# Output stores moved from the sync queue to the scalar engine's DMA queue, with a new placement in the scalar loop and tail

A Trainium2 kernel in raw Bass, reviewed for correctness before it was run.

## The reference

~~~python
import numpy as np
import jax
import jax.numpy as jnp
def _softmax(x, axis=-1):
    return jax.nn.softmax(x, axis=axis)
def _gelu(x):
    return jax.nn.gelu(x, approximate=True)
def _silu(x):
    return jax.nn.silu(x)
def _sigmoid(x):
    return jax.nn.sigmoid(x)
def _layernorm(x, axis=-1, eps=1e-05):
    m = jnp.mean(x, axis=axis, keepdims=True)
    v = jnp.var(x, axis=axis, keepdims=True)
    return (x - m) / jnp.sqrt(v + eps)
def _scatter_add(tgt, idx, src, axis=0):
    return tgt.at[idx].add(src)
def _segment_sum(src, seg, n):
    return jax.ops.segment_sum(src, seg, n)
kernel_name = 'mk_xattn_seq_d1_seqx_r4_10e815'
def setup_inputs(seed: int=0):
    np.random.seed(seed)
    _w = jnp.asarray
    def _rec_inputs():
        import jax
        import jax.numpy as jnp
        _rk = jax.random.key(seed)
        x = -0.0002928 + 1 * jax.random.normal(jax.random.fold_in(_rk, 1), (32, 256, 256), jnp.float32)
        _lenS = 256 - jax.random.randint(jax.random.fold_in(_rk, 7), (32,), 0, max(1, 256 // 4) + 1, jnp.int32)
        _lenS2 = 256 - jax.random.randint(jax.random.fold_in(_rk, 8), (32,), 0, max(1, 256 // 4) + 1, jnp.int32)
        _ctx_1024P = jax.random.normal(jax.random.fold_in(_rk, 11), (32, 16, 256), jnp.float32)
        _ctx_1024c = jax.random.dirichlet(jax.random.fold_in(_rk, 511), 0.3 * jnp.ones((16,), jnp.float32), (32, 256))
        _ctx_1024t = jnp.einsum('bsk,bkd->bsd', _ctx_1024c, _ctx_1024P)
        _ctx_1024t = _ctx_1024t * jax.lax.rsqrt(jnp.mean(jnp.square(_ctx_1024t)) + 1e-12) * 0.953939
        ctx_1024 = -1.39393e-06 + 0.999914 * (_ctx_1024t + 0.3 * jax.random.normal(jax.random.fold_in(_rk, 611), (32, 256, 256), jnp.float32))
        _validS = jnp.arange(256)[None, :] < _lenS[:, None]
        _validS2 = jnp.arange(256)[None, :] < _lenS2[:, None]
        _causal = jnp.tril(jnp.ones((256, 256), dtype=bool))
        mask_BxSxS2_bk1 = jnp.broadcast_to(_validS2[:, None, :], (32, 256, 256))
        return (x, ctx_1024, mask_BxSxS2_bk1)
    x, ctx_1024, mask_BxSxS2_bk1 = _rec_inputs()
    def _L0_xattn_setup():
        import jax, jax.numpy as jnp
        import numpy as np
        B, S, D, H = (2, 512, 256, 16)
        HD = D // H
        EPS = 1e-05
        key = jax.random.key(seed)
        ks = jax.random.split(key, 9)
        q = jax.random.normal(ks[0], (B, S, D), dtype=jnp.float32)
        k = jax.random.normal(ks[1], (B, S, D), dtype=jnp.float32)
        v = jax.random.normal(ks[2], (B, S, D), dtype=jnp.float32)
        sc = 1.0 / np.sqrt(D)
        wq = jax.random.normal(ks[3], (D, D), dtype=jnp.float32) * sc
        wk = jax.random.normal(ks[4], (D, D), dtype=jnp.float32) * sc
        wv = jax.random.normal(ks[5], (D, D), dtype=jnp.float32) * sc
        wo = jax.random.normal(ks[6], (D, D), dtype=jnp.float32) * sc
        gamma = jnp.ones((D,), dtype=jnp.float32)
        beta = jnp.zeros((D,), dtype=jnp.float32)
        causal = ~jnp.tril(jnp.ones((S, S), dtype=bool))
        mask = jnp.broadcast_to(causal, (B, S, S))
        return {'q': q, 'k': k, 'v': v, 'wq': wq, 'wk': wk, 'wv': wv, 'wo': wo, 'gamma': gamma, 'beta': beta, 'mask': mask}
    _L0_xattn_all = _L0_xattn_setup()
    _L0_xattn_in = {k: v for k, v in _L0_xattn_all.items() if k in ('wq', 'wk', 'wv', 'wo', 'gamma', 'beta')}
    del _L0_xattn_all
    return {'x': x, 'ctx_1024': ctx_1024, 'mask_BxSxS2_bk1': mask_BxSxS2_bk1, 'L0_xattn_wq': _L0_xattn_in['wq'], 'L0_xattn_wk': _L0_xattn_in['wk'], 'L0_xattn_wv': _L0_xattn_in['wv'], 'L0_xattn_wo': _L0_xattn_in['wo'], 'L0_xattn_gamma': _L0_xattn_in['gamma'], 'L0_xattn_beta': _L0_xattn_in['beta']}
def reference(x, ctx_1024, mask_BxSxS2_bk1, L0_xattn_wq, L0_xattn_wk, L0_xattn_wv, L0_xattn_wo, L0_xattn_gamma, L0_xattn_beta):
    import jax
    import jax.numpy as jnp
    def _L0_xattn_ref(q, k, v, wq, wk, wv, wo, gamma, beta, mask):
        import jax, jax.numpy as jnp
        import numpy as np
        B, S, D, H = (2, 512, 256, 16)
        HD = D // H
        EPS = 1e-05
        Bq, Lq, _ = q.shape
        Lk = k.shape[1]
        qs = (q @ wq).reshape(Bq, Lq, H, HD).transpose(0, 2, 1, 3)
        ks_ = (k @ wk).reshape(Bq, Lk, H, HD).transpose(0, 2, 1, 3)
        vs = (v @ wv).reshape(Bq, Lk, H, HD).transpose(0, 2, 1, 3)
        scores = jnp.einsum('bhqd,bhkd->bhqk', qs, ks_) / jnp.sqrt(jnp.float32(HD))
        scores = jnp.where(mask[:, None, :, :], -jnp.inf, scores)
        attn_w = jax.nn.softmax(scores, axis=-1)
        attn = jnp.einsum('bhqk,bhkd->bhqd', attn_w, vs)
        attn = attn.transpose(0, 2, 1, 3).reshape(Bq, Lq, H * HD)
        out = attn @ wo + q
        mu = jnp.mean(out, axis=-1, keepdims=True)
        var = jnp.mean((out - mu) ** 2, axis=-1, keepdims=True)
        return (out - mu) / jnp.sqrt(var + EPS) * gamma + beta
    x = _L0_xattn_ref(x, ctx_1024, ctx_1024, L0_xattn_wq, L0_xattn_wk, L0_xattn_wv, L0_xattn_wo, L0_xattn_gamma, L0_xattn_beta, mask_BxSxS2_bk1)
    return x
_drawn_inputs = setup_inputs
def setup_inputs(seed=0):
    import zlib
    import numpy as np
    out = dict(_drawn_inputs(seed))
    spreads = {'L0_xattn_gamma': (1.0, 0.2), 'L0_xattn_beta': (0.0, 0.1)}
    factors = {}
    for name, (base, spread) in spreads.items():
        noise = np.random.default_rng([zlib.crc32(name.encode()), seed]).standard_normal(out[name].shape)
        drawn = base * np.exp(spread * noise) if base else spread * noise
        out[name] = jnp.asarray(drawn.astype(out[name].dtype))
    for name, factor in factors.items():
        out[name] = (out[name] * factor).astype(out[name].dtype)
    return out
~~~

## The kernel before

This version passed the check below.

~~~python
import concourse.bass as bass
from concourse import mybir
from contextlib import ExitStack
F32 = mybir.dt.float32
F32R = mybir.dt.float32r
BF16 = mybir.dt.bfloat16
U8 = mybir.dt.uint8
U16 = mybir.dt.uint16
I32 = mybir.dt.int32
ACT = mybir.ActivationFunctionType
ALU = mybir.AluOpType
AX = mybir.AxisListType
P = 128
BIG = 2.0 ** 100
EPS = 1e-5
N_CONST = 15
UNROLL = 4
class Batch:
    def __init__(self, t, c):
        self.t, self.c = t, c
        self.n = c if isinstance(t, int) and t == 0 else t * UNROLL + c
        self.ring = c % UNROLL
        self.side = c % 2
        self.round = c // UNROLL if isinstance(t, int) else t + c // UNROLL
        self.turn = c // 2 if isinstance(t, int) else t * (UNROLL // 2) + c // 2
    def __add__(self, n):
        return Batch(self.t, self.c + n)
    def __sub__(self, n):
        return Batch(self.t, self.c - n)
    def from_(self, n):
        return self.c >= n
    def exists(self, batches):
        return not isinstance(self.t, int) or self.c < batches
def build(nc, x, ctx_in, mask, wq, wk, wv, wo, gamma, beta, out):
    B, S, D = x.shape
    SK = ctx_in.shape[1]
    H, HD = 16, 16
    SCALE = float(HD) ** -0.5
    QT = S // P
    DT = D // P
    BK = 64
    ALL = SK // BK
    HG = P // HD
    NG = H // HG
    NP = H // 2
    PQ = 32
    LOOKS = 4
    HH = HG // 2
    HALF = [slice(0, BK), slice(BK, P)]
    ctx = ExitStack()
    with ctx:
        def sb(name, shape, dt=F32):
            return ctx.enter_context(nc.sbuf_tensor(name, shape, dt))
        def pb(name, shape, dt=F32):
            return ctx.enter_context(nc.psum_tensor(name, shape, dt))
        def sem(name):
            return ctx.enter_context(nc.semaphore(name))
        ident = sb("ident", [P, P])
        ident_b = sb("ident_b", [P, P], BF16)
        head_rows = sb("head_rows", [P, HG])
        head_of_key = sb("head_of_key", [P, NG, HH, BK])
        zeros = sb("zeros", [P, NG * S])
        ones_pair = sb("ones_pair", [P, PQ])
        half_neg = sb("half_neg", [P, QT])
        neg_one = sb("neg_one", [P, QT])
        wq_in = sb("wq_in", [P, DT, D])
        wk_in = sb("wk_in", [P, DT, D])
        wv_sb = sb("wv_sb", [P, DT, D])
        wo_sb = sb("wo_sb", [P, DT, D])
        gamma_sb = sb("gamma_sb", [P, D])
        beta_sb = sb("beta_sb", [P, D])
        x_in = [sb(f"x_in{n}", [P, QT, D]) for n in range(UNROLL)]
        c_in = sb("c_in", [P, UNROLL * ALL // 2, D])
        m_in = sb("m_in", [P, B * QT, SK], U8)
        mask_b = [sb(f"mask_b{n}", [P, QT, ALL, 2, BK], BF16) for n in range(2)]
        xT = sb("xT", [P, DT, S])
        cT = sb("cT", [P, DT, ALL * BK])
        q_mask = [[sb(f"q_mask{h}{n}", [P, ALL, NG, S], F32R) for n in range(2)] for h in range(2)]
        q_max = [[sb(f"q_max{h}{n}", [P, NG, S], F32R) for n in range(2)] for h in range(2)]
        q_rest = [[sb(f"q_rest{h}{n}", [P, NG, S], F32R) for n in range(2)] for h in range(2)]
        kT_hi = sb("kT_hi", [P, NG, ALL, BK], F32R)
        kT_lo = sb("kT_lo", [P, NG, ALL, BK], F32R)
        k_hi = sb("k_hi", [P, ALL, NG, HG, BK], F32R)
        k_lo = sb("k_lo", [P, ALL, NG, HG, BK], F32R)
        v_pair = sb("v_pair", [P, 2 * ALL, NP, PQ])
        row_max = sb("row_max", [P, ALL, QT * H])
        all_max = sb("all_max", [P, QT * H])
        neg_max = sb("neg_max", [P, QT, 2, BK])
        probs = sb("probs", [P, NP, S])
        sums = sb("sums", [P, NG * S])
        recips = sb("recips", [P, NG * S])
        attn_raw = sb("attn_raw", [P, NG * S])
        attn = sb("attn", [P, NG * S])
        z = [sb(f"z{n}", [P, QT, D]) for n in range(2)]
        stats = sb("stats", [P, QT, 6])
        moments = [sb(f"moments{n}", [P, QT, 2]) for n in range(2)]
        var_eps = [sb(f"var_eps{n}", [P, QT]) for n in range(2)]
        rstd = [sb(f"rstd{n}", [P, QT]) for n in range(2)]
        mu_rstd = [sb(f"mu_rstd{n}", [P, QT]) for n in range(2)]
        shift = [sb(f"shift{n}", [P, QT]) for n in range(2)]
        zn = [sb(f"zn{n}", [P, QT, D]) for n in range(2)]
        zg = sb("zg", [P, QT, D])
        y = [sb(f"y{n}", [P, QT, D]) for n in range(2)]
        least = sb("least", [P, LOOKS])
        least_row = sb("least_row", [P, 1])
        least_all = sb("least_all", [1, 1])
        one_block = sb("one_block", [1, 1], I32)
        sc = pb("sc", [P, NP * S])
        p_x = pb("p_x", [P, 512])
        p_q = pb("p_q", [P, 512])
        p_y = pb("p_y", [P, 512])
        p_k = pb("p_k", [P, 512])
        mask_ps = p_q[:, :].bitcast(BF16)
        s_const = sem("s_const")
        s_const_r = sem("s_const_r")
        s_weights = sem("s_weights")
        s_affine = sem("s_affine")
        s_mask_in = [sem(f"s_mask_in{n}") for n in range(LOOKS)]
        s_look = sem("s_look")
        s_look_turned = sem("s_look_turned")
        s_one_block = sem("s_one_block")
        s_x_loaded = [sem(f"s_x_loaded{n}") for n in range(UNROLL)]
        class Way:
            def __init__(self, name, blocks):
                def sem_(what):
                    return sem(f"{name}_{what}")
                self.KB = blocks
                self.K0 = SK - blocks * BK
                self.TILES = (blocks + 1) // 2
                self.PB = 2 * self.TILES // blocks
                self.c_loaded = [sem_(f"c_loaded{n}") for n in range(UNROLL)]
                self.mask = sem_("mask")
                self.x_turned = sem_("x_turned")
                self.c_turned = sem_("c_turned")
                self.m_turned = sem_("m_turned")
                self.x_copied = sem_("x_copied")
                self.c_copied = sem_("c_copied")
                self.m_copied = sem_("m_copied")
                self.k_proj = sem_("k_proj")
                self.q_proj = sem_("q_proj")
                self.v_proj = sem_("v_proj")
                self.k_rounded = sem_("k_rounded")
                self.k_copied = sem_("k_copied")
                self.k_hi_spread = sem_("k_hi_spread")
                self.k_lo_spread = sem_("k_lo_spread")
                self.q_rounded = sem_("q_rounded")
                self.q_copied = sem_("q_copied")
                self.q_rest = sem_("q_rest")
                self.v_copied = sem_("v_copied")
                self.max_mm = sem_("max_mm")
                self.max_red = sem_("max_red")
                self.all_max = sem_("all_max")
                self.neg_max = sem_("neg_max")
                self.max_turned = sem_("max_turned")
                self.max_copied = [sem_(f"max_copied{n}") for n in range(2)]
                self.score = [sem_(f"score{n}") for n in range(2)]
                self.exp = [sem_(f"exp{n}") for n in range(2)]
                self.sums = sem_("sums")
                self.pv = sem_("pv")
                self.sums_copied = sem_("sums_copied")
                self.pv_copied = sem_("pv_copied")
                self.recip = sem_("recip")
                self.attn = sem_("attn")
                self.out_mm = sem_("out_mm")
                self.z = sem_("z")
                self.stats = sem_("stats")
                self.moments = sem_("moments")
                self.var = sem_("var")
                self.rstd = sem_("rstd")
                self.mu_rstd = sem_("mu_rstd")
                self.shift = sem_("shift")
                self.zn = sem_("zn")
                self.zg = sem_("zg")
                self.y = sem_("y")
                self.stored = [sem_(f"stored{n}") for n in range(2)]
            def leads(self, b):
                return self.PB == 1 or b.side == 0
            def tiles(self, b):
                return (b.n if self.PB == 1 else b.turn) + 1
            def tile(self, b):
                return b.ring * self.TILES // self.PB
            def blk(self, b, kb):
                return b.side if self.PB == 2 else kb
        last_block, all_blocks = Way("last", 1), Way("all", ALL)
        block = ctx.enter_context(nc.Block())
        def slots(eng, slot):
            for i in range(UNROLL):
                slot(Batch(0, i))
            with eng.Fori(0, B // UNROLL - 2) as t:
                for u in range(UNROLL):
                    slot(Batch(t, UNROLL + u))
            for i in range(B - UNROLL, B):
                slot(Batch(0, i))
        def take_way(eng, program):
            eng.wait_ge(s_one_block, 1)
            found = eng.value_load(one_block[0:1, 0:1], min_val=0, max_val=1)
            with eng.If(found != 0):
                program(last_block)
            with eng.Else():
                program(all_blocks)
        @block.sync
        def _(sp):
            x_v = x.rearrange("b (p t) d -> b p t d", t=QT)
            o_v = out.rearrange("b (p t) d -> b p t d", t=QT)
            def load_x(b):
                sp.dma_start(x_in[b.ring][:, :, :],
                             x_v[bass.ds(b.n, 1), :, :, :].squeeze(0)).then_inc(s_x_loaded[b.ring], 16)
            for to, d in ((wq_in, wq), (wk_in, wk), (wv_sb, wv), (wo_sb, wo)):
                sp.dma_start(to[:, :, :], d.rearrange("(t p) n -> p t n", p=P)).then_inc(s_weights, 16)
            for i in range(UNROLL):
                load_x(Batch(0, i))
            def program(w):
                c_v = ctx_in.rearrange("(m n) (t p) d -> m n p t d", n=w.PB, p=P)
                def load_ctx(b):
                    if b.from_(UNROLL):
                        sp.wait_ge(w.c_turned, w.tiles(b) - UNROLL // w.PB)
                    for n in range(w.PB):
                        rows = HALF[n] if w.PB == 2 else slice(0, P)
                        sp.dma_start(c_in[rows, w.tile(b):w.tile(b) + w.TILES, :],
                                     c_v[bass.ds(w.tiles(b) - 1, 1), n, (BK if w.PB == 2 else 0):, w.K0 // P:, :]
                                     .squeeze(0)).then_inc(w.c_loaded[b.ring], 16)
                def store(b):
                    sp.wait_ge(w.y, b.n + 1)
                    sp.dma_start(o_v[bass.ds(b.n, 1), :, :, :].squeeze(0),
                                 y[b.side][:, :, :]).then_inc(w.stored[b.side], 16)
                def slot(i):
                    if w.leads(i):
                        load_ctx(i)
                    if i.from_(UNROLL):
                        sp.wait_ge(w.z, i.n - (UNROLL - 1))
                        load_x(i)
                    if i.from_(UNROLL):
                        store(i - UNROLL)
                slots(sp, slot)
                for b in range(B - UNROLL, B):
                    store(Batch(0, b))
                for n in range(2):
                    sp.wait_ge(w.stored[n], 16 * (B // 2))
            take_way(sp, program)
        @block.gpsimd
        def _(pool):
            made = [0]
            def step(ins):
                made[0] += 1
                ins.then_inc(s_const, 1)
                pool.wait_ge(s_const, made[0])
            step(pool.memset(ident[:, :], 0.0))
            step(pool.affine_select(out=ident[:, :], in_=ident[:, :], compare_op=ALU.not_equal, fill=1.0, base=0,
                                    pattern=[[-1, P]], channel_multiplier=1))
            step(pool.memset(head_rows[:, :], 1.0))
            step(pool.affine_select(out=head_rows[:, :], in_=head_rows[:, :], compare_op=ALU.is_ge, fill=0.0, base=0,
                                    pattern=[[-HD, HG]], channel_multiplier=1))
            step(pool.affine_select(out=head_rows[:, :], in_=head_rows[:, :], compare_op=ALU.is_ge, fill=0.0,
                                    base=HD - 1, pattern=[[HD, HG]], channel_multiplier=-1))
            step(pool.memset(head_of_key[:, :, :, :], 0.0))
            for half in range(2):
                v = head_of_key[(1 - half) * BK:(1 - half) * BK + H, :, :, :]
                step(pool.affine_select(out=v, in_=v, compare_op=ALU.not_equal, fill=1.0, base=-half * HH,
                                        pattern=[[-HG, NG], [-1, HH], [0, BK]], channel_multiplier=1))
            step(pool.memset(zeros[:, :], 0.0))
            step(pool.memset(ones_pair[:, :], 0.0))
            for half in range(2):
                step(pool.memset(ones_pair[half * BK:(half + 1) * BK, half * HD:(half + 1) * HD], 1.0))
            step(pool.memset(half_neg[:, :], -0.5))
            step(pool.memset(neg_one[:, :], -1.0))
            step(pool.memset(v_pair[:, :, :, :], 0.0))
            pool.wait_ge(s_affine, 32)
            def program(w):
                KB = w.KB
                def spread(b, kT, to, copied, spread_):
                    pool.wait_ge(copied, w.tiles(b))
                    if b.from_(w.PB):
                        pool.wait_ge(w.exp[1], (b.n + 1 - w.PB) * KB)
                    for kb in range(KB):
                        n = w.blk(b, kb)
                        for half in range(2):
                            r, heads = HALF[half], slice(half * HH, (half + 1) * HH)
                            last = pool.tensor_tensor(
                                to[r, n, :, heads, :],
                                kT[r, :, n, :].bitcast(F32).unsqueeze(2).to_broadcast([BK, NG, HH, BK]),
                                head_rows[r, heads].unsqueeze(1).unsqueeze(3).to_broadcast([BK, NG, HH, BK]),
                                ALU.mult)
                            if half == 1:
                                last.then_inc(spread_, 1)
                                pool.wait_ge(spread_, b.n * KB + (kb + 1))
                def spread_hi(b):
                    spread(b, kT_hi, k_hi, w.k_rounded, w.k_hi_spread)
                def spread_lo(b):
                    spread(b, kT_lo, k_lo, w.k_copied, w.k_lo_spread)
                def quotients(b):
                    pool.wait_ge(w.recip, b.n + 1)
                    if b.from_(1):
                        pool.wait_ge(w.out_mm, b.n)
                    pool.wait_ge(w.pv_copied, b.n + 1)
                    pool.tensor_tensor(attn[:, :], attn_raw[:, :], recips[:, :], ALU.mult).then_inc(w.attn, 1)
                    pool.wait_ge(w.attn, b.n + 1)
                def scales(b):
                    m = b.side
                    pool.wait_ge(w.var, b.n + 1)
                    if b.from_(2):
                        pool.wait_ge(w.zn, b.n - 1)
                    pool.tensor_tensor(rstd[m][:, :], var_eps[m][:, :], half_neg[:, :], ALU.pow).then_inc(w.rstd, 1)
                    pool.wait_ge(w.rstd, b.n + 1)
                    pool.tensor_tensor(mu_rstd[m][:, :], moments[m][:, :, 0], rstd[m][:, :],
                                       ALU.mult).then_inc(w.mu_rstd, 1)
                    pool.wait_ge(w.mu_rstd, b.n + 1)
                    pool.tensor_tensor(shift[m][:, :], mu_rstd[m][:, :], neg_one[:, :], ALU.mult).then_inc(w.shift, 1)
                    pool.wait_ge(w.shift, b.n + 1)
                def affine(b):
                    m = b.side
                    pool.wait_ge(w.zn, b.n + 1)
                    pool.tensor_tensor(zg[:, :, :], zn[m][:, :, :],
                                       gamma_sb[:, :].unsqueeze(1).to_broadcast([P, QT, D]),
                                       ALU.mult).then_inc(w.zg, 1)
                    pool.wait_ge(w.zg, b.n + 1)
                    if b.from_(2):
                        pool.wait_ge(w.stored[m], b.turn * 16)
                    pool.tensor_tensor(y[m][:, :, :], zg[:, :, :],
                                       beta_sb[:, :].unsqueeze(1).to_broadcast([P, QT, D]),
                                       ALU.add).then_inc(w.y, 1)
                spread_hi(Batch(0, 0))
                spread_lo(Batch(0, 0))
                def slot(i):
                    more = (i + 1).exists(B)
                    if more:
                        spread_hi(i + 1)
                    if i.from_(3):
                        affine(i - 3)
                    if i.from_(1):
                        quotients(i - 1)
                    if more:
                        spread_lo(i + 1)
                    if i.from_(2):
                        scales(i - 2)
                slots(pool, slot)
                affine(Batch(0, B - 3))
                quotients(Batch(0, B - 1))
                for b in range(B - 2, B):
                    scales(Batch(0, b))
                    affine(Batch(0, b))
            take_way(pool, program)
        @block.scalar
        def _(act):
            m_v = mask.rearrange("b (p t) k -> p b t k", t=QT)
            for n in range(LOOKS):
                r = slice(n * B // LOOKS, (n + 1) * B // LOOKS)
                act.dma_start(m_in[:, r.start * QT:r.stop * QT, :].rearrange("p (b t) k -> p b t k", t=QT),
                              m_v[:, r, :, :]).then_inc(s_mask_in[n], 16)
            act.dma_start(gamma_sb[:, :], gamma.partition_broadcast(P)).then_inc(s_affine, 16)
            act.dma_start(beta_sb[:, :], beta.partition_broadcast(P)).then_inc(s_affine, 16)
            for n in range(LOOKS):
                act.wait_ge(s_mask_in[n], 16)
            def program(w):
                KB = w.KB
                def mask_addend(b):
                    for t in range(QT):
                        last = act.activation(
                            mask_b[b.side][:, t, 0:KB, :, :],
                            m_in[:, bass.ds(b.n * QT + t, 1), w.K0:].squeeze(1).rearrange("p (k c) -> p k c", k=KB)
                            .unsqueeze(2).to_broadcast([P, KB, 2, BK]), ACT.Copy, scale=-BIG)
                    last.then_inc(w.mask, 1)
                def copies(b):
                    act.wait_ge(w.x_turned, b.n + 1)
                    act.activation(xT[:, :, :], p_x[:, :].rearrange("p (t s) -> p t s", t=DT),
                                   ACT.Copy).then_inc(w.x_copied, 1)
                    if w.leads(b):
                        act.wait_ge(w.c_turned, w.tiles(b))
                        act.activation(cT[:, :, 0:w.TILES * P],
                                       p_k[:, 0:DT * w.TILES * P].rearrange("p (t c) -> p t c", t=DT),
                                       ACT.Copy).then_inc(w.c_copied, 1)
                    act.wait_ge(w.m_turned, b.n + 1)
                    for half in range(2):
                        r = HALF[1 - half]
                        for g in range(NG):
                            last = act.activation(q_mask[half][b.side][r, 0:KB, g, :],
                                                  mask_ps[r, 0:KB * S].rearrange("p (k s) -> p k s", k=KB), ACT.Copy)
                    last.then_inc(w.m_copied, 1)
                def round_q(b):
                    act.wait_ge(w.q_proj, b.n + 1)
                    for half in range(2):
                        r = HALF[half]
                        for kb in range(KB):
                            last = act.activation(q_mask[half][b.side][r, kb, :, :],
                                                  p_q[r, :].rearrange("p (g s) -> p g s", g=NG), ACT.Copy)
                    last.then_inc(w.q_rounded, 1)
                def copy_q(b):
                    act.wait_ge(w.q_rounded, b.n + 1)
                    for half in range(2):
                        r = HALF[half]
                        last = act.activation(q_max[half][b.side][r, :, :],
                                              q_mask[half][b.side][r, 0, :, :].bitcast(F32), ACT.Copy)
                    last.then_inc(w.q_copied, 1)
                def max_rows(b):
                    act.wait_ge(w.max_turned, b.n + 1)
                    act.activation(q_max[0][b.side][BK:BK + H, :, :],
                                   p_x[BK:BK + H, 0:S].unsqueeze(1).to_broadcast([H, NG, S]),
                                   ACT.Copy).then_inc(w.max_copied[0], 1)
                def exps(b, kb):
                    half = NP // 2
                    for a in range(2):
                        act.wait_ge(w.score[a], b.n * KB + (kb + 1))
                        act.activation(
                            probs[:, a * half:(a + 1) * half, :],
                            sc[:, a * half * S:(a + 1) * half * S].rearrange("p (j s) -> p j s", j=half),
                            ACT.Exp, scale=SCALE).then_inc(w.exp[a], 1)
                def attn_copies(b):
                    act.wait_ge(w.sums, b.n + 1)
                    if b.from_(1):
                        act.wait_ge(w.attn, b.n)
                    act.activation(sums[:, :], p_x[:, :], ACT.Copy).then_inc(w.sums_copied, 1)
                    act.wait_ge(w.pv, (b.n + 1) * KB)
                    act.activation(attn_raw[:, :], p_k[:, :], ACT.Copy).then_inc(w.pv_copied, 1)
                def normalise(b):
                    m = b.side
                    act.wait_ge(w.shift, b.n + 1)
                    if b.from_(2):
                        act.wait_ge(w.zg, b.n - 1)
                    for t in range(QT):
                        last = act.activation(zn[m][:, t, :], z[m][:, t, :], ACT.Identity, bias=shift[m][:, t:t + 1],
                                              scale=rstd[m][:, t:t + 1])
                    last.then_inc(w.zn, 1)
                mask_addend(Batch(0, 0))
                mask_addend(Batch(0, 1))
                copies(Batch(0, 0))
                round_q(Batch(0, 0))
                copy_q(Batch(0, 0))
                def slot(i):
                    more = (i + 1).exists(B)
                    if more:
                        copies(i + 1)
                    if i.from_(3):
                        normalise(i - 3)
                    max_rows(i)
                    if more:
                        round_q(i + 1)
                    exps(i, 0)
                    if more:
                        copy_q(i + 1)
                    if (i + 2).exists(B):
                        mask_addend(i + 2)
                    for kb in range(1, KB):
                        exps(i, kb)
                    attn_copies(i)
                slots(act, slot)
                for b in range(B - 3, B):
                    normalise(Batch(0, b))
            take_way(act, program)
        @block.vector
        def _(dve):
            dve.wait_ge(s_const, N_CONST)
            dve.tensor_copy(ident_b[:, :], ident[:, :])
            for half in range(2):
                r, heads = HALF[1 - half], slice(half * HH, (half + 1) * HH)
                for n in range(ALL):
                    dve.tensor_copy(k_hi[r, n, :, heads, :],
                                    ident[r, r].unsqueeze(1).unsqueeze(2).to_broadcast([BK, NG, HH, BK]))
                    dve.tensor_copy(k_lo[r, n, :, heads, :], head_of_key[r, :, :, :])
            for n in range(2):
                for half in range(2):
                    r = HALF[1 - half]
                    dve.tensor_copy(q_max[half][n][r, :, :], zeros[r, :].rearrange("p (g s) -> p g s", g=NG))
                    dve.tensor_copy(q_rest[half][n][r, :, :],
                                    zeros[r, :].rearrange("p (g s) -> p g s", g=NG))
            last = dve.tensor_copy(neg_max[:, :, :, :], zeros[:, 0:QT * P].rearrange("p (q n c) -> p q n c", q=QT, n=2))
            last.then_inc(s_const_r, 1)
            for n in range(LOOKS):
                r = slice(n * B * QT // LOOKS, (n + 1) * B * QT // LOOKS)
                dve.wait_ge(s_mask_in[n], 16)
                dve.tensor_reduce(least[:, n:n + 1], m_in[:, r, 0:SK - BK].bitcast(U16), AX.XY,
                                  ALU.min).then_inc(s_look, 1)
            dve.wait_ge(s_look, LOOKS)
            dve.tensor_reduce(least_row[:, :], least[:, :], AX.X, ALU.min).then_inc(s_look, 1)
            dve.wait_ge(s_look_turned, 1)
            dve.tensor_reduce(least_all[:, :], p_q[0:1, 0:P], AX.X, ALU.min).then_inc(s_look, 1)
            dve.wait_ge(s_look, LOOKS + 2)
            dve.tensor_scalar(one_block[:, :], least_all[:, :], 257.0, None, ALU.is_ge).then_inc(s_one_block, 1)
            def program(w):
                KB = w.KB
                def k_copies(b):
                    dve.wait_ge(w.k_proj, w.tiles(b))
                    if b.from_(1):
                        dve.wait_ge(w.k_lo_spread, b.n * KB)
                    n = 2 * w.TILES
                    ps = p_k[:, 0:NG * n * BK].rearrange("p (g k c) -> p g k c", g=NG, k=n)
                    hi, lo = kT_hi[:, :, 0:n, :], kT_lo[:, :, 0:n, :]
                    dve.tensor_copy(hi, ps).then_inc(w.k_rounded, 1)
                    dve.wait_ge(w.k_rounded, w.tiles(b))
                    dve.tensor_tensor(lo, ps, hi.bitcast(F32), ALU.subtract).then_inc(w.k_copied, 1)
                def q_rests(b):
                    dve.wait_ge(w.q_rounded, b.n + 1)
                    for half in range(2):
                        r = HALF[half]
                        last = dve.tensor_tensor(q_rest[half][b.side][r, :, :],
                                                 p_q[r, :].rearrange("p (g s) -> p g s", g=NG),
                                                 q_mask[half][b.side][r, 0, :, :].bitcast(F32), ALU.subtract)
                    last.then_inc(w.q_rest, 1)
                def v_copies(b):
                    dve.wait_ge(w.v_proj, w.tiles(b))
                    if w.PB == 2 and b.from_(4):
                        dve.wait_ge(w.pv, b.n - 2)
                    for t in range(w.TILES):
                        for n in range(2):
                            to = b.ring + n if w.PB == 2 else b.side * ALL + 2 * t + n
                            for half in range(2):
                                last = dve.tensor_copy(
                                    v_pair[HALF[half], to, :, half * HD:(half + 1) * HD],
                                    p_y[HALF[n], t * D:(t + 1) * D]
                                    .rearrange("p (j h d) -> p j h d", h=2, d=HD)[:, :, half, :])
                    last.then_inc(w.v_copied, 1)
                def maxima(b):
                    for kb in range(KB):
                        dve.wait_ge(w.max_mm, b.n * KB + (kb + 1))
                        dve.tensor_reduce(row_max[:, kb, :], sc[:, :].rearrange("p (r c) -> p r c", c=BK), AX.X,
                                          ALU.max).then_inc(w.max_red, 1)
                    dve.wait_ge(w.max_red, (b.n + 1) * KB)
                    if KB > 1:
                        dve.tensor_reduce(all_max[:, :], row_max[:, :, :].rearrange("p k r -> p r k"), AX.X,
                                          ALU.max).then_inc(w.all_max, 1)
                        dve.wait_ge(w.all_max, b.n + 1)
                    dve.tensor_scalar(neg_max[:, :, :, 0:H],
                                      (all_max[:, :] if KB > 1 else row_max[:, 0, :])
                                      .rearrange("p (q h) -> p q h", h=H).unsqueeze(2).to_broadcast([P, QT, 2, H]),
                                      -BIG / 2, -1.0, ALU.max, ALU.mult).then_inc(w.neg_max, 1)
                def max_rows(b):
                    dve.wait_ge(w.max_turned, b.n + 1)
                    dve.tensor_copy(q_max[1][b.side][0:H, :, :],
                                    p_x[0:H, 0:S].unsqueeze(1).to_broadcast([H, NG, S])).then_inc(w.max_copied[1], 1)
                def residual(b):
                    dve.wait_ge(w.out_mm, b.n + 1)
                    if b.from_(2):
                        dve.wait_ge(w.zn, b.n - 1)
                    dve.tensor_tensor(z[b.side][:, :, :], p_y[:, :].rearrange("p (t d) -> p t d", t=QT),
                                      x_in[b.ring][:, :, :], ALU.add).then_inc(w.z, 1)
                def reciprocals(b):
                    dve.wait_ge(w.sums_copied, b.n + 1)
                    if b.from_(1):
                        dve.wait_ge(w.attn, b.n)
                    dve.reciprocal(recips[:, :], sums[:, :]).then_inc(w.recip, 1)
                def statistics(b):
                    dve.wait_ge(w.z, b.n + 1)
                    for t in range(QT):
                        last = dve.bn_stats(stats[:, t, :], z[b.side][:, t, :])
                    last.then_inc(w.stats, 1)
                def variance_waits(b):
                    dve.wait_ge(w.stats, b.n + 1)
                    if b.from_(2):
                        dve.wait_ge(w.shift, b.n - 1)
                def variance(b):
                    m = b.side
                    for t in range(QT):
                        last = dve.bn_aggr(moments[m][:, t, :], stats[:, t, :])
                    last.then_inc(w.moments, 1)
                    dve.wait_ge(w.moments, b.n + 1)
                    dve.tensor_scalar(var_eps[m][:, :], moments[m][:, :, 1], EPS, None, ALU.add).then_inc(w.var, 1)
                k_copies(Batch(0, 0))
                q_rests(Batch(0, 0))
                v_copies(Batch(0, 0))
                maxima(Batch(0, 0))
                def slot(i):
                    more = (i + 1).exists(B)
                    if more and w.leads(i + 1):
                        k_copies(i + 1)
                    max_rows(i)
                    if i.from_(2):
                        residual(i - 2)
                        statistics(i - 2)
                        variance_waits(i - 2)
                    if i.from_(1):
                        reciprocals(i - 1)
                    if i.from_(2):
                        variance(i - 2)
                    if more:
                        q_rests(i + 1)
                        if w.leads(i + 1):
                            v_copies(i + 1)
                        maxima(i + 1)
                slots(dve, slot)
                for b in (Batch(0, B - 2), Batch(0, B - 1)):
                    if b.c == B - 1:
                        reciprocals(b)
                    residual(b)
                    statistics(b)
                    variance_waits(b)
                    variance(b)
            take_way(dve, program)
        @block.tensor
        def _(pe):
            pe.wait_ge(s_const, N_CONST)
            pe.wait_ge(s_const_r, 1)
            pe.wait_ge(s_look, LOOKS + 1)
            pe.transpose(p_q[0:1, 0:P], least_row[:, :], ident[:, :]).then_inc(s_look_turned, 1)
            pe.wait_ge(s_weights, 64)
            def program(w):
                KB, TK = w.KB, w.TILES * P
                def turn(b):
                    n = b.ring
                    pe.wait_ge(s_x_loaded[n], (b.round + 1) * 16)
                    if w.leads(b):
                        pe.wait_ge(w.c_loaded[n], (b.round + 1) * (16 * w.PB))
                    pe.wait_ge(w.mask, b.n + 1)
                    if b.from_(1):
                        pe.wait_ge(w.q_rest, b.n)
                    if b.from_(2):
                        pe.wait_ge(w.sums_copied, b.n - 1)
                    for t in range(DT):
                        for q in range(QT):
                            last = pe.transpose(p_x[:, t * S + q * P:t * S + (q + 1) * P],
                                                x_in[n][:, q, t * P:(t + 1) * P], ident[:, :])
                    last.then_inc(w.x_turned, 1)
                    if w.leads(b):
                        if b.from_(2):
                            pe.wait_ge(w.pv_copied, b.n - 1)
                        for t in range(DT):
                            for k in range(w.TILES):
                                last = pe.transpose(p_k[:, t * TK + k * P:t * TK + (k + 1) * P],
                                                    c_in[:, w.tile(b) + k, t * P:(t + 1) * P], ident[:, :])
                        last.then_inc(w.c_turned, 1)
                    for kb in range(KB):
                        for q in range(QT):
                            last = pe.transpose(mask_ps[:, kb * S + q * P:kb * S + (q + 1) * P],
                                                mask_b[b.side][:, q, kb, :, :], ident_b[:, :])
                    last.then_inc(w.m_turned, 1)
                def project_k(b):
                    pe.wait_ge(w.c_copied, w.tiles(b))
                    for g in range(NG):
                        for t in range(DT):
                            last = pe.matmul(p_k[:, g * TK:(g + 1) * TK], wk_in[:, t, g * P:(g + 1) * P],
                                             cT[:, t, 0:TK], start=(t == 0), stop=(t == DT - 1))
                    last.then_inc(w.k_proj, 1)
                def project_q(b):
                    pe.wait_ge(w.m_copied, b.n + 1)
                    pe.wait_ge(w.x_copied, b.n + 1)
                    for g in range(NG):
                        for t in range(DT):
                            last = pe.matmul(p_q[:, g * S:(g + 1) * S], wq_in[:, t, g * P:(g + 1) * P], xT[:, t, :],
                                             start=(t == 0), stop=(t == DT - 1))
                    last.then_inc(w.q_proj, 1)
                def project_v(b):
                    if b.from_(3):
                        pe.wait_ge(w.z, b.n - 2)
                    for k in range(w.TILES):
                        for t in range(DT):
                            last = pe.matmul(p_y[:, k * D:(k + 1) * D], cT[:, t, k * P:(k + 1) * P], wv_sb[:, t, :],
                                             start=(t == 0), stop=(t == DT - 1))
                    last.then_inc(w.v_proj, 1)
                def max_scores(b):
                    pe.wait_ge(w.m_copied, b.n + 1)
                    pe.wait_ge(w.q_rounded, b.n + 1)
                    pe.wait_ge(w.k_hi_spread, (b.n + 1) * KB)
                    if b.from_(1):
                        pe.wait_ge(w.exp[1], b.n * KB)
                    for kb in range(KB):
                        if kb:
                            pe.wait_ge(w.max_red, b.n * KB + kb)
                        n = w.blk(b, kb)
                        for q in range(QT):
                            for g in range(NG):
                                for half in range(2):
                                    c = (q * NG + g) * HG + half * HH
                                    last = pe.matmul(sc[:, c * BK:(c + HH) * BK],
                                                     q_mask[half][b.side][:, kb, g, q * P:(q + 1) * P],
                                                     k_hi[:, n, g, half * HH:(half + 1) * HH, :],
                                                     start=True, stop=True)
                        last.then_inc(w.max_mm, 1)
                def turn_max(b):
                    pe.wait_ge(w.neg_max, b.n + 1)
                    if (b + 1).exists(B):
                        pe.wait_ge(w.x_copied, b.n + 2)
                    else:
                        pe.wait_ge(w.sums_copied, B - 1)
                    for q in range(QT):
                        last = pe.transpose(p_x[:, q * P:(q + 1) * P], neg_max[:, q, :, :], ident[:, :])
                    last.then_inc(w.max_turned, 1)
                def scores(b, kb):
                    m, n = b.side, w.blk(b, kb)
                    if kb == 0:
                        pe.wait_ge(w.max_copied[0], b.n + 1)
                        pe.wait_ge(w.max_copied[1], b.n + 1)
                        pe.wait_ge(w.k_lo_spread, (b.n + 1) * KB)
                        pe.wait_ge(w.q_copied, b.n + 1)
                        pe.wait_ge(w.q_rest, b.n + 1)
                    else:
                        pe.wait_ge(w.exp[1], b.n * KB + kb)
                    for j in range(NP):
                        to = sc[:, j * S:(j + 1) * S]
                        g, c = j // (NP // NG), j % (NP // NG)
                        half = 2 * c // HH
                        hi, lo = (k[:, n, g, 2 * c:2 * c + 2, :] for k in (k_hi, k_lo))
                        pe.matmul(to, hi, q_mask[half][m][:, kb, g, :], start=True, stop=False)
                        pe.matmul(to, hi, q_rest[half][m][:, g, :], start=False, stop=False)
                        last = pe.matmul(to, lo, q_max[half][m][:, g, :], start=False, stop=True)
                        if j % (NP // 2) == NP // 2 - 1:
                            last.then_inc(w.score[j // (NP // 2)], 1)
                def weigh(b, kb):
                    if kb == 0:
                        pe.wait_ge(w.v_copied, w.tiles(b))
                        if (b + 1).exists(B):
                            if w.leads(b + 1):
                                pe.wait_ge(w.k_copied, w.tiles(b + 1))
                            elif b.from_(1):
                                pe.wait_ge(w.pv_copied, b.n)
                        else:
                            pe.wait_ge(w.pv_copied, B - 1)
                    v = b.ring if w.PB == 2 else b.side * ALL + kb
                    for g in range(NG):
                        pe.wait_ge(w.exp[g], b.n * KB + (kb + 1))
                        for to, left in ((p_x, None), (p_k, v_pair)):
                            for c in range(NP // NG):
                                j = g * (NP // NG) + c
                                last = pe.matmul(to[c * PQ:(c + 1) * PQ, g * S:(g + 1) * S],
                                                 ones_pair[:, :] if left is None else left[:, v, j, :],
                                                 probs[:, j, :], start=(kb == 0 and g == 0), stop=(kb == KB - 1),
                                                 skip_group_check=True)
                            if left is None and g == NG - 1 and kb == KB - 1:
                                last.then_inc(w.sums, 1)
                    last.then_inc(w.pv, 1)
                def out_project(b):
                    pe.wait_ge(w.attn, b.n + 1)
                    if (b + 2).exists(B):
                        pe.wait_ge(w.v_copied, w.tiles(b + 2))
                    for q in range(QT):
                        for g in range(NG):
                            last = pe.matmul(p_y[:, q * D:(q + 1) * D], attn[:, g * S + q * P:g * S + (q + 1) * P],
                                             wo_sb[:, g, :], start=(g == 0), stop=(g == NG - 1))
                    last.then_inc(w.out_mm, 1)
                def project(b):
                    project_k(b)
                    project_q(b)
                    project_v(b)
                turn(Batch(0, 0))
                project(Batch(0, 0))
                max_scores(Batch(0, 0))
                def slot(i):
                    more = (i + 1).exists(B)
                    if more:
                        turn(i + 1)
                    if i.from_(2):
                        out_project(i - 2)
                    if more and w.leads(i + 1):
                        project_k(i + 1)
                    turn_max(i)
                    if more:
                        project_q(i + 1)
                    scores(i, 0)
                    if more and w.leads(i + 1):
                        project_v(i + 1)
                    weigh(i, 0)
                    for kb in range(1, KB):
                        scores(i, kb)
                        weigh(i, kb)
                    if more:
                        max_scores(i + 1)
                slots(pe, slot)
                out_project(Batch(0, B - 2))
                pe.wait_ge(w.z, B - 1)
                out_project(Batch(0, B - 1))
            take_way(pe, program)
_INS = ['x', 'ctx_1024', 'mask_BxSxS2_bk1', 'L0_xattn_wq', 'L0_xattn_wk', 'L0_xattn_wv', 'L0_xattn_wo',
        'L0_xattn_gamma', 'L0_xattn_beta']
def kernel(**inputs):
    import numpy as np
    import concourse.bacc as bacc
    from concourse.bass_utils import run_bass_kernel_spmd
    nc = bacc.Bacc("TRN2", target_bir_lowering=False, num_devices=1)
    arrays, args = {}, []
    for name in _INS:
        a = np.ascontiguousarray(inputs[name])
        arrays[name] = a
        args.append(nc.dram_tensor(name, a.shape, mybir.dt.from_np(a.dtype), kind="ExternalInput").ap())
    shape = inputs['x'].shape
    out = nc.dram_tensor("out", shape, F32, kind="ExternalOutput").ap()
    build(nc, *args, out)
    r = run_bass_kernel_spmd(nc, [arrays], core_ids=[0])
    return r.results[0]["out"]
~~~

## The change

The result stores leave the sync engine, so that its stream only prefetches `x` and context tiles and never waits for a finished batch. The scalar engine now issues each store four slots after its batch's own slot, just after `normalise(i - 3)`, where its wait on `w.y` should already be met. After the loop, batch `B - UNROLL` is stored before the last normalisations, the other three are stored after them, and the scalar engine waits for both `stored` semaphores.

~~~diff
--- before.py
+++ after.py
@@ -200,9 +200,8 @@
                 program(all_blocks)
         @block.sync
         def _(sp):
             x_v = x.rearrange("b (p t) d -> b p t d", t=QT)
-            o_v = out.rearrange("b (p t) d -> b p t d", t=QT)
             def load_x(b):
                 sp.dma_start(x_in[b.ring][:, :, :],
                              x_v[bass.ds(b.n, 1), :, :, :].squeeze(0)).then_inc(s_x_loaded[b.ring], 16)
             for to, d in ((wq_in, wq), (wk_in, wk), (wv_sb, wv), (wo_sb, wo)):
@@ -218,25 +217,15 @@
                         rows = HALF[n] if w.PB == 2 else slice(0, P)
                         sp.dma_start(c_in[rows, w.tile(b):w.tile(b) + w.TILES, :],
                                      c_v[bass.ds(w.tiles(b) - 1, 1), n, (BK if w.PB == 2 else 0):, w.K0 // P:, :]
                                      .squeeze(0)).then_inc(w.c_loaded[b.ring], 16)
-                def store(b):
-                    sp.wait_ge(w.y, b.n + 1)
-                    sp.dma_start(o_v[bass.ds(b.n, 1), :, :, :].squeeze(0),
-                                 y[b.side][:, :, :]).then_inc(w.stored[b.side], 16)
                 def slot(i):
                     if w.leads(i):
                         load_ctx(i)
                     if i.from_(UNROLL):
                         sp.wait_ge(w.z, i.n - (UNROLL - 1))
                         load_x(i)
-                    if i.from_(UNROLL):
-                        store(i - UNROLL)
                 slots(sp, slot)
-                for b in range(B - UNROLL, B):
-                    store(Batch(0, b))
-                for n in range(2):
-                    sp.wait_ge(w.stored[n], 16 * (B // 2))
             take_way(sp, program)
         @block.gpsimd
         def _(pool):
             made = [0]
@@ -340,8 +329,9 @@
                     affine(Batch(0, b))
             take_way(pool, program)
         @block.scalar
         def _(act):
+            o_v = out.rearrange("b (p t) d -> b p t d", t=QT)
             m_v = mask.rearrange("b (p t) k -> p b t k", t=QT)
             for n in range(LOOKS):
                 r = slice(n * B // LOOKS, (n + 1) * B // LOOKS)
                 act.dma_start(m_in[:, r.start * QT:r.stop * QT, :].rearrange("p (b t) k -> p b t k", t=QT),
@@ -418,8 +408,12 @@
                     for t in range(QT):
                         last = act.activation(zn[m][:, t, :], z[m][:, t, :], ACT.Identity, bias=shift[m][:, t:t + 1],
                                               scale=rstd[m][:, t:t + 1])
                     last.then_inc(w.zn, 1)
+                def store(b):
+                    act.wait_ge(w.y, b.n + 1)
+                    act.dma_start(o_v[bass.ds(b.n, 1), :, :, :].squeeze(0),
+                                  y[b.side][:, :, :]).then_inc(w.stored[b.side], 16)
                 mask_addend(Batch(0, 0))
                 mask_addend(Batch(0, 1))
                 copies(Batch(0, 0))
                 round_q(Batch(0, 0))
@@ -429,8 +423,10 @@
                     if more:
                         copies(i + 1)
                     if i.from_(3):
                         normalise(i - 3)
+                    if i.from_(UNROLL):
+                        store(i - UNROLL)
                     max_rows(i)
                     if more:
                         round_q(i + 1)
                     exps(i, 0)
@@ -441,10 +437,15 @@
                     for kb in range(1, KB):
                         exps(i, kb)
                     attn_copies(i)
                 slots(act, slot)
+                store(Batch(0, B - UNROLL))
                 for b in range(B - 3, B):
                     normalise(Batch(0, b))
+                for b in range(B - 3, B):
+                    store(Batch(0, b))
+                for n in range(2):
+                    act.wait_ge(w.stored[n], 16 * (B // 2))
             take_way(act, program)
         @block.vector
         def _(dve):
             dve.wait_ge(s_const, N_CONST)
~~~

## The check

The check is the build for the chip, then a run in the instruction-level simulator with its race detector on. The run must end, and the outputs must be finite and agree with the reference within bounds. The ways it can end:

A. it passes
B. a data race: two accesses to the same memory (SBUF, PSUM or DRAM) that nothing orders, a PSUM bank conflict among them
C. a semaphore race: a wait that different increments can meet, or an increment or clear that is not ordered with a wait and can change what the wait sees
D. deadlock or hang: instructions wait on each other for ever, whether the build finds the cycle, the simulator stops, or the run times out
E. NaN or inf turns up in an output or on the way
F. wrong values: finite, but they differ from the reference by more than the check allows
G. a read of memory that was never written or still holds another tile's data, or an access out of bounds
H. the build refuses the kernel: no space, an operand or instruction that the hardware rules do not allow, or a check of the builder such as low-precision accumulation
I. the chip stops the program with an error

## The review, before the run

Only the issuer and position of the stores change. The risks are a cycle through ACT, reuse of `y`, the `stored` counts, and any ordering SP lost.

**Steady-state cycle.** In ACT slot i, `store(i - UNROLL)` waits for `w.y >= i-3`, which `affine(i-4)` in Pool slot i-1 supplies.
- That affine needs `w.zn >= i-3`, from `normalise(i-4)` in ACT slot i-1.
- It needs `w.stored[m]` to cover store(i-6), issued in ACT slot i-2.
- `spread_hi(i)` precedes it and needs at most `w.exp[1] >= i*KB`, from ACT slot i-1. It also needs `k_rounded`, which traces to `copies(i)` in ACT slot i-1.

Nothing reaches forward into ACT slot i. The preceding `normalise(i-3)` already waits for `w.shift >= i-2`. That comes from `scales(i-3)`, later in the same Pool slot than `affine(i-4)`, so the store adds no new dependency on Pool.

**Tail, B = 32.** This place deserves the least trust, because Pool needs stores that ACT now issues among its own waits.
- ACT slot 31 runs normalise(28), then store(27).
- Store(28) needs y>=29. Pool slot 31 supplies it from affine(28), which needs zn>=29 and stored[0]>=224 (through store 26). Both are available.
- Normalise(29) needs shift>=30, from scales(29) in Pool slot 31.
- Affine(29) needs zn>=30 and stored[1]>=224, ending with store(27). Both are available.
- Normalise(30) needs shift>=31, from scales(30) after affine(29) and quotients(31). Those quotients wait on attn_copies(31), which ACT has already run, and on out_mm>=31.
- Affine(30) needs stored[0]>=240, so store(28) must precede normalise(31). `store(Batch(0, B - UNROLL))` does.
- Normalise(31) needs shift>=32, after affine(30).
- Affine(31) needs stored[1]>=240, which store(29) supplies right after normalise(31). Store(29) needs only y>=30. Store(30) and store(31) follow with y>=31 and y>=32.

No cycle was found.

**`y` buffers.** Pool writes them and the DMA reads them. `act.wait_ge(w.y, b.n + 1)` orders the read, and `pool.wait_ge(w.stored[m], b.turn * 16)` orders the rewrite two batches later. Moving the queue preserves both edges.

**`stored` counts.** The Fori loop covers i = 4..27 and stores 0..23. The static slots store 24..27 and the tail 28..31. Each side gets 16 stores, 256 increments, matching `16 * (B // 2)`. Store(b+2) needs y(b+2), which Pool produces only after waiting for store(b). One DMA per semaphore is in flight, so no wait can be met by mixed partial increments. The DMA page of the Trainium skill says only the full 16 means that all data landed, and each wait uses full multiples.

**What SP lost.** SP no longer waits on `w.y`, so it may run ahead.
- `load_x(i)` still waits for `w.z >= i-3`. Residual(i-4) is the last reader of that `x_in` ring slot, and its `out_mm` wait puts PE's transposes earlier.
- `load_ctx` still waits on `c_turned`: `n-3` for four ring slots of two tiles each, or `turn-1` for two paired tiles. PE waits on `c_loaded` before turning, so loads of different rounds sharing a semaphore stay separated.

No load relied on the store wait.

**Termination.** ACT now waits for both final store counts. PE consumes every load, so SP may finish early.

**Build.** `o_v` is rebuilt in the scalar function and `store` is defined before use. A plain fp32 copy is legal on ACT's hardware descriptor queue. The register offset `bass.ds(b.n, 1)` uses ACT's own loop value, as `mask_addend` already does. `Batch(t, u)` gives n = 4t+u and the right side. Some residual risk lies in register use on ACT.

**Numerics and initialisation.** No arithmetic, layout or PSUM access changes. The output rows and `y[b.side]` are the same.

Chances: A 93%, B 1.5%, C 1%, D 2%, E 0.2%, F 0.5%, G 0.3%, H 1.2%, I 0.3%.

Forecast: A.

## The result

The version failed with a data race.

~~~text
RaceCondition: Single-core race (core 0)
WRITE(y1) without proper synchronization with prior op READ(y1) that updates last_stored1 to 32, but this WRITE only waited on last_stored1 >= 16. The prior op is SDMA packets on HWDGE queue of Activation (qActDynamicHW) engines 0,1,2,3,4,5,6,7,8,9,10,11,12,13,14,15 (#9 on engine 0).
Prior Instruction I-1640 : ACT DMACopy out=[dt.float32@out_set:R[Activation_tmp_1638][[512, 128], [1, 512]], R64[Activation_bcreg1_lo:Activation_bcreg1_hi]] in=[dt.float32@y1_set:[[512, 128], [1, 512]], R64[Activation_bcreg1_lo:Activation_bcreg1_hi]] queue=qActDynamicHW mode=Copy oob_is_err=True cce_op=AluOpType.bypass single_packet=False ant_dge_precooked=True  update:S[last_stored1]+=16
Current Instruction I-402 :  PL TensorTensor wait:S[last_zg]>=R[Pool_tmp_397] out=[dt.float32@y1_set:[[512, 128], [1, 512]]] in=[dt.float32@zg_set:[[512, 128], [1, 512]], dt.float32@beta_sb_set:[[256, 128], [0, 2], [1, 256]]] op=AluOpType.add  update:S[last_y]++1
~~~

## The repair

A later version passed the same check. Against the failing version:

~~~diff
--- before.py
+++ after.py
@@ -15,6 +15,7 @@
 EPS = 1e-5
 N_CONST = 15
 UNROLL = 4
+PEEL = 6
 class Batch:
     def __init__(self, t, c):
         self.t, self.c = t, c
@@ -184,12 +185,13 @@
         last_block, all_blocks = Way("last", 1), Way("all", ALL)
         block = ctx.enter_context(nc.Block())
         def slots(eng, slot):
-            for i in range(UNROLL):
+            loops = (B - PEEL - 2) // UNROLL
+            for i in range(PEEL):
                 slot(Batch(0, i))
-            with eng.Fori(0, B // UNROLL - 2) as t:
+            with eng.Fori(0, loops) as t:
                 for u in range(UNROLL):
-                    slot(Batch(t, UNROLL + u))
-            for i in range(B - UNROLL, B):
+                    slot(Batch(t, PEEL + u))
+            for i in range(PEEL + loops * UNROLL, B):
                 slot(Batch(0, i))
         def take_way(eng, program):
             eng.wait_ge(s_one_block, 1)
@@ -201,6 +203,7 @@
         @block.sync
         def _(sp):
             x_v = x.rearrange("b (p t) d -> b p t d", t=QT)
+            o_v = out.rearrange("b (p t) d -> b p t d", t=QT)
             def load_x(b):
                 sp.dma_start(x_in[b.ring][:, :, :],
                              x_v[bass.ds(b.n, 1), :, :, :].squeeze(0)).then_inc(s_x_loaded[b.ring], 16)
@@ -218,13 +221,23 @@
                         sp.dma_start(c_in[rows, w.tile(b):w.tile(b) + w.TILES, :],
                                      c_v[bass.ds(w.tiles(b) - 1, 1), n, (BK if w.PB == 2 else 0):, w.K0 // P:, :]
                                      .squeeze(0)).then_inc(w.c_loaded[b.ring], 16)
+                def store(b):
+                    sp.wait_ge(w.y, b.n + 1)
+                    sp.dma_start(o_v[bass.ds(b.n, 1), :, :, :].squeeze(0),
+                                 y[b.side][:, :, :]).then_inc(w.stored[b.side], 16)
                 def slot(i):
                     if w.leads(i):
                         load_ctx(i)
                     if i.from_(UNROLL):
                         sp.wait_ge(w.z, i.n - (UNROLL - 1))
                         load_x(i)
+                    if i.from_(UNROLL + 1):
+                        store(i - (UNROLL + 1))
                 slots(sp, slot)
+                for b in range(B - UNROLL - 1, B):
+                    store(Batch(0, b))
+                for n in range(2):
+                    sp.wait_ge(w.stored[n], 16 * (B // 2))
             take_way(sp, program)
         @block.gpsimd
         def _(pool):
@@ -330,7 +343,6 @@
             take_way(pool, program)
         @block.scalar
         def _(act):
-            o_v = out.rearrange("b (p t) d -> b p t d", t=QT)
             m_v = mask.rearrange("b (p t) k -> p b t k", t=QT)
             for n in range(LOOKS):
                 r = slice(n * B // LOOKS, (n + 1) * B // LOOKS)
@@ -409,10 +421,6 @@
                         last = act.activation(zn[m][:, t, :], z[m][:, t, :], ACT.Identity, bias=shift[m][:, t:t + 1],
                                               scale=rstd[m][:, t:t + 1])
                     last.then_inc(w.zn, 1)
-                def store(b):
-                    act.wait_ge(w.y, b.n + 1)
-                    act.dma_start(o_v[bass.ds(b.n, 1), :, :, :].squeeze(0),
-                                  y[b.side][:, :, :]).then_inc(w.stored[b.side], 16)
                 mask_addend(Batch(0, 0))
                 mask_addend(Batch(0, 1))
                 copies(Batch(0, 0))
@@ -424,8 +432,6 @@
                         copies(i + 1)
                     if i.from_(3):
                         normalise(i - 3)
-                    if i.from_(UNROLL):
-                        store(i - UNROLL)
                     max_rows(i)
                     if more:
                         round_q(i + 1)
@@ -438,13 +444,8 @@
                         exps(i, kb)
                     attn_copies(i)
                 slots(act, slot)
-                store(Batch(0, B - UNROLL))
                 for b in range(B - 3, B):
                     normalise(Batch(0, b))
-                for b in range(B - 3, B):
-                    store(Batch(0, b))
-                for n in range(2):
-                    act.wait_ge(w.stored[n], 16 * (B // 2))
             take_way(act, program)
         @block.vector
         def _(dve):
~~~

## Which parts matter

Each of these was run through the same check:

- only the part of the repair at lines 18 to 18 (from `class Batch:`) of the failing version: failed with a data race, as before
- only the part of the repair at lines 221 to 221 (from `def slot(i):`) of the failing version: failed with a data race, as before
- only the part of the repair at lines 427 to 447 (from `if i.from_(UNROLL):`) of the failing version: deadlocked ("DeadlockException: Deadlock detected! / simulate(): machine quiescent with 21 timeline(s) still parked — deadlock: /   core 0 I-1553: parked on SemWait { wait: SyncWait { sync_type: semaphore, id: 153, ant_name: Some("last_attn"), wait_mode: sem_ge_reg, wait_value: None, wait_reg: Some("Activation_tmp_1467") }, receive_overhead_ns: 8 }")
- the repair without its part at lines 227 to 333 (from `slots(sp, slot)`) of the failing version: deadlocked ("DeadlockException: Deadlock detected! / simulate(): machine quiescent with 21 timeline(s) still parked — deadlock: /   core 0 I-1512: parked on SemWait { wait: SyncWait { sync_type: semaphore, id: 153, ant_name: Some("last_attn"), wait_mode: sem_ge_imm, wait_value: Some(5), wait_reg: None }, receive_overhead_ns: 8 }")
- the repair without its part at lines 412 to 415 (from `def store(b):`) of the failing version: passed the check

## Why

The rewrite of `y` has a guard that is left out once per loop trip. `affine` waits for the old store only under `if b.from_(2)`, and `from_` returns `self.c >= n`. It tests the static part of the index, not the batch number.

In the failing version `slots` passes `Batch(t, UNROLL + u)`, and Pool calls `affine(i - 3)`. The constants are therefore c = 1, 2, 3, 4. For u = 0, c is 1 and `pool.wait_ge(w.stored[m], b.turn * 16)` is not emitted. That suits batch 1 at t = 0. The same instructions also serve batches 5, 9, 13, 17 and 21.

The message's numbers give the trip:
- On side 1 the stores are those of batches 1, 3 and 5, which bring `stored[1]` to 16, 32 and 48.
- `affine(3)` has c = 3 and turn 1, so it waits for 16.
- The next write of `y1` is `affine(5)`, at t = 1 and u = 0, with no wait.
- The read that raises `last_stored1` to 32 is store(3). The tool reports this pair: a write that "only waited on last_stored1 >= 16".

ACT issues store(3) in slot 7, before `normalise(5)` in slot 8, so `affine(5)` follows its issue but not its completion. Pool's wait in `affine(4)` is for `stored[0]` at 32, which covers store(0) and store(2) but not store(3).

The guard was already missing in the version that passed. There, another path covered it:
- `affine(5)` waits for `w.zn` at 6.
- ACT's `normalise(5)` stands after `copies(9)`, which waits for `x_turned` at 10.
- PE's `turn(9)` waits for `s_x_loaded[1]` at 48, which load_x(9) completes.
- SP issued load_x(9) in slot 9, after store(3) in slot 7, on the same queue.

The DMA page of the Trainium skill says that a later descriptor's completion on one engine's queue shows the earlier one has finished reading. Moving the stores to the ACT queue cut this path. That the detector follows the same rule is inferred from the earlier pass; nothing printed states it.

The repair does two things:
- `PEEL = 6` and the new `slots` make `affine(i - 3)` start at c = 3 in the loop, so the guard is emitted in every loop slot. This cures the missing wait.
- The stores return to SP. store(3) would now stand in SP slot 8, still ahead of load_x(9) in slot 9, so the old path is restored too.

The shown runs do not separate these two. `PEEL` with the stores left on ACT, and stores on SP without the peel but with `UNROLL + 1`, were not run. The earlier version shows that SP stores at distance `UNROLL` pass without the peel. By the code, the peel alone supplies the missing wait. A guard in `affine` that is emitted for every loop trip would do the same; not run.

The constant `PEEL = 6` alone changes nothing, because nothing uses it, and that run raced as before. An unused `store` definition on SP also raced as before. The repair passed with the unused `store` left in ACT, so that deletion is cleanup.

The two deadlocks come from having no store call at all. In Pool slot 5, `affine(2)` stands before `quotients(4)`. In ACT slot 5, `attn_copies(5)` waits for `attn` at 5, which `quotients(4)` would raise. Pool waits in `affine(2)` for `stored[0]` at 16, which nothing raises, so ACT waits for Pool. The immediate 5 in the second message fits this. These runs say nothing about the race.

## On a chip

It could do harm: Pool may overwrite `y1` while store(3) is still reading it, and batch 3's output rows could then hold batch 5's values with no error. This rests on the code and on the Trainium skill's DMA page, by which the issue of a DMA does not show that its data has moved; the full semaphore count does. How often the timing would let it happen is not shown.

## The review in hindsight

The step that failed is "`pool.wait_ge(w.stored[m], b.turn * 16)` orders the rewrite two batches later. Moving the queue preserves both edges." It assumed that this line is emitted for every batch. The line sits under `if b.from_(2)`, and `from_` compares `self.c`, which is 1 for `affine(i - 3)` at u = 0 in the loop. Writing out c for the four loop slots shows the hole.

The same assumption carries the claims "Store(b+2) needs y(b+2), which Pool produces only after waiting for store(b)" and "One DMA per semaphore is in flight". For b + 2 = 5, 9, 13, 17 and 21 the first is untrue and no wait ensures the second.

The section on what SP lost asked whether any load had relied on the store's wait. It did not ask whether a later write of `y` had relied on loads queued behind the store. Its tracing of the tail and of the store counts agrees with the code; the failing run, which ended with the race, does not test it. The tail batches are static, so their c equals n and the hole does not appear there.

## What to carry to other kernels

When a wait is emitted under a condition evaluated at build time, compute that condition for every slot of the loop body: a test on the static part of an index is fixed for all trips. When a DMA moves to another queue, list what was ordered only because later transfers stood behind it on the old one, and find the explicit semaphore wait that replaces it. A version that passed can hold a missing wait that an unrelated queue order was covering.
